# A change to a kernel

A Trainium2 kernel in raw Bass. Each change is traced through the code before it is run; then its result is given, and at the end why.

## The inputs

From the reference program:

~~~python
kernel_name = 'mk_gnn_resnorm_d4_gnn_r16_a645b5'
~~~

The reference program's inputs, by name, type and shape:

~~~text
x: float32 [3125, 64]
src: int32 [100000]
dst: int32 [100000]
edge_attr_4: float32 [100000, 4]
edge_type_9: int32 [100000]
node_vec: float32 [3125]
L0_gnn_Wq: float32 [64, 64]
L0_gnn_bq: float32 [64]
L0_gnn_Wk: float32 [64, 64]
L0_gnn_bk: float32 [64]
L0_gnn_Wv: float32 [64, 64]
L0_gnn_bv: float32 [64]
L0_gnn_Wo: float32 [64, 64]
L0_gnn_bo: float32 [64]
L0_gnn_Wf: float32 [64, 64]
L0_gnn_bf: float32 [64]
L0_gnn_gamma: float32 [64]
L0_gnn_beta: float32 [64]
L1_gnn_W: float32 [64, 64]
L1_gnn_We: float32 [3, 64]
L1_gnn_be: float32 [64]
L1_gnn_Wpre: float32 [192, 64]
L1_gnn_bpre: float32 [64]
L1_gnn_Wpost: float32 [832, 64]
L1_gnn_bpost: float32 [64]
L1_gnn_Wih: float32 [64, 192]
L1_gnn_bih: float32 [192]
L1_gnn_Whh: float32 [64, 192]
L1_gnn_bhh: float32 [192]
L2_gnn_W1a: float32 [64, 128]
L2_gnn_b1a: float32 [128]
L2_gnn_W1b: float32 [128, 128]
L2_gnn_b1b: float32 [128]
L2_gnn_W2a: float32 [128, 128]
L2_gnn_b2a: float32 [128]
L2_gnn_W2b: float32 [128, 128]
L2_gnn_b2b: float32 [128]
L2_gnn_Wlin: float32 [128, 64]
L2_gnn_blin: float32 [64]
L3_gnn_weights: float32 [3, 18, 64, 64]
L3_gnn_biases: float32 [3, 18, 64]
~~~

## The kernel

This version passes the check below. Parts that the changes do not touch are left out, as marked.

~~~python
from contextlib import ExitStack, nullcontext
import concourse.bass as bass
from concourse import mybir
F32 = mybir.dt.float32
BF16 = mybir.dt.bfloat16
I32 = mybir.dt.int32
I16 = mybir.dt.int16
U8 = mybir.dt.uint8
ALU = mybir.AluOpType
ACT = mybir.ActivationFunctionType
X_AXIS = mybir.AxisListType.X
P = 128
N, E, C, R = 3125, 100000, 64, 9
NB = 25
NP = NB * P
NV = N // NB
HEADS, HD = 4, 16
SLOTS = 16
REC = 6
EP, EW = 80, 1250
ROW = 125
NROW = E // ROW
NSTAGE = 2
STEPS = 6400
SP_ = STEPS // P
HI = 25
GW = 512
DIGITS = (0, 3, 8, 11, 16, 19, 22)
BINS = 64
BIG = 1.0e30
EPS = 1e-5
KV = 2 * C + 3
LREC = 8 * SLOTS
GBUF = SLOTS * KV
OWN = 3 * C + 3
GROUPS = [list(range(g, min(g + 4, NB))) for g in range(0, NB, 4)]
PARTS = [(0, 17), (17, 25)]
PAIRS = [list(range(g, min(g + 2, NB))) for g in range(0, NB, 2)]
def build(nc, a, out):
    dram = lambda name, shape, dt=F32: nc.dram_tensor(name, shape, dt, kind="Internal").ap()
# ... lines 41 to 56 left out
    with ExitStack() as ctx:
        sb = lambda name, shape, dt=F32: ctx.enter_context(nc.sbuf_tensor(name, shape, dt))
        sem = lambda name: ctx.enter_context(nc.semaphore(name))
        arena = sb("arena", [P, 26600])
        def at(off, parts, *shape, dt=F32):
            n = 1
            for s in shape:
                n *= s
            v = arena[0:parts, off:off + n]
            if dt != F32:
                v = v.bitcast(dt)
            if len(shape) == 2:
                v = v.rearrange("p (a b) -> p a b", b=shape[1])
            if len(shape) == 3:
                v = v.rearrange("p (a b c) -> p a b c", b=shape[1], c=shape[2])
            return v
# ... lines 73 to 88 left out
        G = [at(0, P, SLOTS, KV), at(GBUF, P, SLOTS, KV)]
# ... lines 90 to 124 left out
        sumL3 = at(23700, P, NB, C)
        T1 = sb("T1", [P, NP])
        T2 = sb("T2", [P, NP])
        xN = sb("xN", [P, NB, C])
# ... lines 129 to 140 left out
        codes = sb("codes", [P, NB, 3])
        identB = sb("identB", [P, P], BF16)
        masks = [sb(f"mask{u}", [P, SLOTS])[:] for u in range(2)]
        lin = [sb(f"lin{u}", [P, 8, SLOTS]) for u in range(2)]
        row_of = [lin[u][:, 0].bitcast(I32) for u in range(2)]
        ewm, relation, neg, pos = ([lin[u][:, k] for u in range(2)] for k in (1, 2, 3, 4))
        eam = [lin[u][:, 5:8].rearrange("p k s -> p (k s)").rearrange("p (s k) -> p s k", k=3) for u in range(2)]
        eaT = [sb(f"eaT{u}", [3 * SLOTS, P])[:] for u in range(2)]
        Wslots = sb("Wslots", [3 * SLOTS, SLOTS, C])
        WeR = sb("WeR", [C, SLOTS, 3])
        score = [sb(f"score{u}", [P, SLOTS, HEADS]) for u in range(2)]
        expd = [sb(f"expd{u}", [P, SLOTS, HEADS]) for u in range(2)]
        red = sb("red", [P, 2 * C + 4])
        rel_off = sb("rel_off", [P, R, SLOTS])
        negrel = sb("negrel", [P, R])
        oh_lo = sb("oh_lo", [ROW, 2, 4, P], BF16)
        oh_hi = sb("oh_hi", [ROW, 2, 4, NB * R], BF16)
        part = sb("hist_part", [ROW, NROW])[:]
        code = sb("hist_code", [ROW, NROW])[:]
        htyp = at(22650, ROW, NROW, dt=I32)
        zerosb = sb("zerosb", [P, GW], BF16)
        edge_sums = sb("edge_sums", [P, 3, NB])
        ident = sb("ident", [P, P])
        nodeI = sb("nodeI", [P, NB], I32)
        nodeF = sb("nodeF", [P, NB])
        slotI = sb("slotI", [P, SLOTS], I32)
        slotF = sb("slotF", [P, SLOTS])
        relI = sb("relI", [P, R], I32)
        laneI = sb("laneI", [P, P], I16)
        codeI = sb("codeI", [P, NB * R], I16)
        gI = sb("gI", [P, SP_], I32)
        gF = sb("gF", [P, SP_])
        triU = sb("triU", [P, P])
        binI = sb("binI", [P, BINS + 1], I32)
# ... lines 175 to 217 left out
        tp = ctx.enter_context(nc.psum_tensor("tp", [P, 2, 512], F32))
        mm = ctx.enter_context(nc.psum_tensor("mm", [P, 2, 512], F32))
        l3 = ctx.enter_context(nc.psum_tensor("l3", [P, 3, 512], F32))
        hist = ctx.enter_context(nc.psum_tensor("hist", [P, 512], F32))
# ... lines 222 to 244 left out
        hist_in, hist_oh, hist_mm, hist_done, hist_out = (
            sem(n) for n in ("hist_in", "hist_oh", "hist_mm", "hist_done", "hist_out"))
# ... lines 247 to 280 left out
            def __init__(self, name, windows):
                if windows:
                    self.win_ready = sem(name + "_win_ready")
                    self.rec_landed = [sem(f"{name}_rec_landed{u}") for u in range(2)]
                    self.rec_used = sem(name + "_rec_used")
                self.rows_landed = [sem(f"{name}_rows_landed{u}") for u in range(2)]
                self.free = sem(name + "_free")
        LOOP0, LOOP1, LOOP2, LOOP3 = (Gather(f"loop{n}", n != 1) for n in range(4))
        block = ctx.enter_context(nc.Block())
        NCONST = 13
        NW = 42
        TP_H1 = 8 * len(GROUPS)
        MM_MLP = [1 + k * len(GROUPS) + 3 * len(PAIRS) for k in (3, 5)]
# ... lines 294 to 304 left out
        WMAX = 64 * (NB - 1) + 32 + SLOTS
# ... lines 306 to 319 left out
        S = lambda k: small[:, k, :]
        SI = lambda k: smallI[:, k, :]
        def bc(ap2, n):
            return ap2.unsqueeze(2).to_broadcast([ap2.shape[0], ap2.shape[1], n])
        def bm(ap2, n):
            return ap2.unsqueeze(1).to_broadcast([ap2.shape[0], n, ap2.shape[1]])
        @block.sync
        def _(sp):
# ... lines 328 to 330 left out
            dst_rows = a["dst"].rearrange("(p n) -> p n", p=EP)
            dma(dst_next[0:EP - 1], dst_rows[1:, 0:1], allow_slow_non_contiguous=True).then_inc(edges_in, 16)
            dma(dst_next[EP - 1:], dst_rows[EP - 1:, EW - 1:]).then_inc(edges_in, 16)
            dma(src_sb, a["src"].rearrange("(p n) -> p n", p=EP)).then_inc(edges_in, 16)
# ... lines 335 to 341 left out
            with sp.If(flag > 0):
                with sp.Fori(0, EP // 2) as i:
                    for u in range(2):
                        sp.wait_ge(chunk_used, 2 * i + u + 1)
                        dma(chunk[u], dst_rows[bass.ds(2 * i + u, 1)].to_broadcast([P, EW])).then_inc(chunk_in[u], 16)
                sp.wait_ge(counts_done, 1)
                dma(ptr_tab.rearrange("(p b) -> p b", b=NB), S(START_)).then_inc(ptr_set, 16)
# ... lines 349 to 355 left out
            sp.wait_ge(tmin_out, 16)
            dma(tminB, row(tmin_tab).to_broadcast([P, NROW])).then_inc(tmin_in, 16)
            sp.wait_ge(rec_built, 1)
            dma(rec_tab[0:E, :].rearrange("(p n) c -> p n c", p=EP), rec_sb).then_inc(rec_out, 16)
# ... lines 360 to 365 left out
            sp.wait_ge(plan_done, RANKS)
            dma(hsrc, a["src"].rearrange("(p n) -> p n", p=ROW)).then_inc(hist_in, 16)
            dma(htyp, a["edge_type_9"].rearrange("(p n) -> p n", p=ROW)).then_inc(hist_in, 16)
            sp.wait_ge(plan_done, CODES)
            dma(kv_rows[:, :, 2 * C:], codes[:]).then_inc(codes_out, 16)
# ... lines 371 to 385 left out
            def lin_rows(i, u):
                return lin_tab[u][bass.ds(i, 1)].rearrange("a p n -> (a p) n")
            def load_index(i, u):
                dma(lin[u][:, 0], lin_rows(i, u)[:, 0:SLOTS]).then_inc(index_in[u], 16)
            def load_attrs(i, u):
                dma(lin[u][:, 1:].rearrange("p k s -> p (k s)"), lin_rows(i, u)[:, SLOTS:]).then_inc(attrs_in[u], 16)
# ... lines 392 to 398 left out
            def load_step(i, u):
                sp.wait_ge(index_used, 2 * i + u + 1)
                load_index(i + 1, u)
                sp.wait_ge(hmin_ready, 2 * i + u + 2)
                load_attrs(i + 1, u)
            with sp.Fori(0, HI) as i:
                sp.wait_ge(pack_split, i + 1)
                dma(pack_sb, at_pack[bass.ds(i, 1)].rearrange("a p n -> (a p) n")).then_inc(pack_in, 16)
                for u in range(2):
                    load_step(i, u)
# ... lines 409 to 423 left out
        def _(pool):
# ... lines 425 to 428 left out
            pool.iota(laneI[:], pattern=[[1, P]], base=0, channel_multiplier=0,
                      allow_small_or_imprecise_dtypes=True).then_inc(consts, 1)
            pool.iota(codeI[:], pattern=[[1, NB * R]], base=0, channel_multiplier=0,
                      allow_small_or_imprecise_dtypes=True).then_inc(consts, 1)
            pool.memset(ident[:], 0.0)
            pool.memset(ones[:], 1.0).then_inc(consts, 1)
# ... lines 435 to 450 left out
            def gather(dst, table, index):
                return pool.indirect_dma_start(dst, None, table, offs(ap=index, axis=0))
            def scatter(table, index, src, **kw):
                return pool.indirect_dma_start(table, offs(ap=index, axis=0), src, None, **kw)
            pool.wait_ge(unsorted_known, 1)
            flag = pool.value_load(unsorted[0:1, 0:1], min_val=0, max_val=1)
            with pool.If(flag > 0):
# ... lines 458 to 462 left out
                with pool.Fori(0, EW) as i:
# ... lines 464 to 467 left out
                    pool.sem_inc(pool_steps, 1)
                    scatter(ptr_rows, ptr_i, next_f[0:EP], bounds_check=NP - 1, oob_is_err=False).then_inc(sort_out, 16)
                    scatter(sorted_dst, pos_i, colD).then_inc(sort_out, 16)
                    scatter(sorted_rec, pos_i, recC).then_inc(sort_out, 16)
# ... lines 472 to 476 left out
            pool.iota(colI, pattern=[[1, GW]], base=0, channel_multiplier=0,
                      allow_small_or_imprecise_dtypes=True).then_inc(col_ready, 1)
            pool.wait_ge(w_spread, 1)
            pool.affine_select(out=Wslots[:], in_=Wslots[:], compare_op=ALU.is_ge, fill=0.0, base=0,
# ... lines 481 to 543 left out
            for b in range(NB):
                pool.wait_ge(final_done, 1 + sum(hi <= b for _, hi in PARTS))
                scatter(out, infoR[:, b, 0:1], sumL3[:, b], bounds_check=N - 1, oob_is_err=False).then_inc(
                    final_out, 16)
            pool.wait_ge(final_out, 16 * NB)
        @block.tensor
        def _(pe):
            ring = {"tp": 0, "mm": 0}
            def transpose_group(aps):
                k = ring["tp"]
                if k >= 2:
                    pe.wait_ge(tp_evac, k - 1)
                for j, ap in enumerate(aps):
                    last = pe.transpose(tp[0:ap.shape[1], k % 2, j * P:(j + 1) * P], ap, ident[:])
                last.then_inc(tp_full, 1)
                ring["tp"] = k + 1
            def transpose_all(src, w=None):
                for g in GROUPS:
                    transpose_group([src(b) for b in g])
                pe.wait_ge(tp_evac, ring["tp"])
            def product_group(parts):
                k = ring["mm"]
                if k >= 2:
                    pe.wait_ge(mm_evac, k - 1)
                for rows, cols, terms in parts:
                    for t, (l, r) in enumerate(terms):
                        last = pe.matmul(mm[0:rows, k % 2, cols[0]:cols[1]], l, r,
                                         start=(t == 0), stop=(t == len(terms) - 1))
                last.then_inc(mm_full, 1)
                ring["mm"] = k + 1
            cols = lambda b: slice(b * P, (b + 1) * P)
            pe.wait_ge(consts, NCONST)
            pe.wait_ge(descents_found, 1)
            pe.matmul(l3[:, 2, 0:2], ones[0:EP, :], descents, start=True, stop=True).then_inc(descents_summed, 1)
            pe.wait_ge(unsorted_known, 1)
            flag = pe.value_load(unsorted[0:1, 0:1], min_val=0, max_val=1)
            with pe.If(flag > 0):
                with pe.Fori(0, EW) as i:
                    pe.wait_ge(column_ready, i + 1)
                    pe.matmul(l3[:, 2, 0:P], colF.to_broadcast([P, P]), ident[:], start=True, stop=True).then_inc(
                        column_spread, 1)
            pe.wait_ge(consts, NCONST)
# ... lines 586 to 597 left out
            pe.wait_ge(plan_done, STARTS)
            pe.matmul(l3[0:P - 1, 1, 0:1], ident[:, 1:P], S(START_)[:, 0:1], start=True, stop=True).then_inc(
                plan_sums, 1)
            pe.wait_ge(plan_done, BINNED)
            pe.matmul(l3[:, 2, 0:BINS], triU[:], own_bin[:], start=True, stop=False)
            pe.matmul(l3[:, 2, 0:BINS], ones[:], reach[:, 1:], start=False, stop=True).then_inc(plan_sums, 1)
            pe.wait_ge(plan_done, MAXIMA)
            pe.transpose(l3[0:NB, 0, 0:P], S(BLKMAX_), ident[:]).then_inc(plan_sums, 1)
            pe.wait_ge(plan_done, ROUNDS)
            pe.matmul(l3[:, 1, 0:NB], bcast[:, 0], triI[:], start=True, stop=True)
            pe.matmul(l3[:, 1, NB:2 * NB], bcast[:, 0], triE[:], start=True, stop=True)
            pe.matmul(l3[:, 1, 2 * NB:3 * NB], bcast[:, 1], ident[0:NB, 0:NB], start=True, stop=True).then_inc(
                plan_sums, 1)
            def clear_counts():
                pe.matmul(l3[:, 0, :], zerosb[:, 0:P], zerosb[:], start=True, stop=True)
            def count_slots(hot):
                for j in range(4):
                    last = pe.matmul(l3[:, 0, :], identB[:], hot[:, j], start=False, stop=True, skip_group_check=True)
                return last
            def transpose_counts(done):
                pe.wait_ge(at_ready, done)
                pe.wait_ge(a_copied, done)
                for c in range(GW // P):
                    last = pe.transpose(tp[:, 0, c * P:(c + 1) * P], packed[:, c * P:(c + 1) * P], ident[:])
                last.then_inc(at_full, 1)
            pe.wait_ge(tp_evac, ring["tp"])
            pe.wait_ge(mm_evac, ring["mm"])
            pe.wait_ge(steps_in, 16)
            pe.wait_ge(oh_ready, 1)
            pe.wait_ge(hist_oh, 1)
            pe.matmul(hist[:, 0:NB * R], zerosb[:, 0:P], zerosb[:, 0:NB * R], start=True, stop=True)
            clear_counts()
            def count_types(g):
                for q in range(2):
                    pe.wait_ge(hist_oh, 2 * g + q + 2)
                    for j in range(4):
                        last = pe.matmul(hist[:, 0:NB * R], oh_lo[:, q, j], oh_hi[:, q, j],
                                         start=False, stop=True, skip_group_check=True)
                    last.then_inc(hist_mm, 1)
            pe.matmul(wsum[1], zerosb[:, 0:P], zerosb[:, 0:C + HEADS], start=True, stop=True)
            pe.drain().then_inc(weighted_sums, 1)
            pe.drain().then_inc(at_full, 1)
            pairs = pe.value_load(totI[0:1, 0:1], min_val=HI + 1, max_val=STEPS // 2 - 8)
            def step0(i, u, with_hist):
                if True:
                    word = pe.value_load(stepW[0:1, bass.ds(2 * i + u, 1)], min_val=0, max_val=WMAX)
                    new = word & 32
                    pe.wait_ge(ohA_ready, 2 * i + u + 1)
                    count_slots(onehotA).then_inc(ohA_summed, 1)
                    with pe.If(new > 0):
                        pe.wait_ge(a_copied, finished(word))
                        clear_counts()
                    for q in range(3):
                        pe.wait_ge(oh_ready, 6 * i + 3 * u + q + 2)
                        count_slots(onehot[:, (u + q) % 2]).then_inc(oh_summed, 1)
                    pe.wait_ge(weighted_ready, 2 * i + u + 1)
                    for s in range(SLOTS):
                        last = pe.matmul(wsum[u], ident[:], weighted[u][:, s], start=(s == 0), stop=(s == SLOTS - 1))
                    last.then_inc(weighted_sums, 1)
                    with pe.If(new > 0):
                        transpose_counts(finished(word))
                    if with_hist:
                        count_types(2 * i + u)
            with pe.Fori(0, HI) as i:
                for u in range(2):
                    step0(i, u, True)
            with pe.Fori(HI, pairs) as i:
                for u in range(2):
                    step0(i, u, False)
            pe.wait_ge(ohA_ready, 2 * pairs + 1)
            count_slots(onehotA).then_inc(ohA_summed, 1)
            transpose_counts(NB)
            pe.wait_ge(at_ready, NB + 1)
            pe.wait_ge(sums_done, WV)
            transpose_all(lambda b: sR[:, b])
            pe.wait_ge(ones_back, 1)
            for g in GROUPS:
                product_group([(P, (C * j, C * (j + 1)), [(T1[0:C + 1, cols(b)], Wo[:])])
                               for j, b in enumerate(g)])
            pe.wait_ge(x_done, X1)
            transpose_all(lambda b: x1R[:, b])
            for g in GROUPS:
                product_group([(C, (0, P * len(g)), [(W1[:], T2[0:C, g[0] * P:(g[-1] + 1) * P])])])
            pe.wait_ge(mm_evac, ring["mm"])
            for pair in PAIRS:
                product_group([(P, (4 * C * j, 4 * C * j + 3 * C), [(T1[0:C + 1, cols(b)], Wabm[:])])
                               for j, b in enumerate(pair)])
            def step1(i, u, with_hist):
                pe.wait_ge(attrs_in[u], 16 * (i + 1))
                pe.matmul(tp[0:3 * SLOTS, u, 0:P], eam[u].rearrange("p s k -> p (s k)"), ident[:],
                          start=True, stop=True).then_inc(attrsT_full, 1)
                pe.wait_ge(attrsT_ready, 2 * i + u + 1)
                pe.wait_ge(h_ready, 2 * i + u + 1)
                for j in range(2):
                    last = pe.matmul(mm[:, j, :], eaT[u], Wslots[:, 8 * j:8 * j + 8].rearrange("p s c -> p (s c)"),
                                     start=True, stop=True)
                last.then_inc(edge_terms, 1)
                if with_hist:
                    count_types(2 * i + u + 2 * HI)
                pe.wait_ge(sq_ready, 2 * i + u + 1)
                pe.wait_ge(sums_used, 2 * i + u + 1)
                for s in range(SLOTS):
                    last = pe.matmul(l3[:, u, 0:2 * C + R], ident[:], hh[u][:, s], start=(s == 0), stop=(s == SLOTS - 1))
                last.then_inc(sums_full, 1)
            pe.wait_ge(mm_evac, ring["mm"])
            pe.wait_ge(w_diag, 1)
            pe.matmul(l3[:, 1, 0:2 * C + R], zerosb[:, 0:P], zerosb[:, 0:2 * C + R], start=True, stop=True).then_inc(
                sums_full, 1)
            pairs = pe.value_load(totI[0:1, 0:1], min_val=HI + 1, max_val=STEPS // 2 - 8)
            with pe.Fori(0, HI) as i:
                for u in range(2):
                    step1(i, u, True)
            with pe.Fori(HI, pairs) as i:
                for u in range(2):
                    step1(i, u, False)
            pe.wait_ge(edges_counted, 1)
            pe.matmul(l3[:, 2, 0:1], ones[:], totF[:, 0:1], start=True, stop=True).then_inc(edges_known, 1)
            pe.wait_ge(sums_done, AGG)
            for h in range(2):
# ... lines 717 to 719 left out
            for g in GROUPS:
                product_group([(P, (P * j, P * (j + 1)),
                                [(aggT[h][:, cols(b)], Wagg[:, h].rearrange("p a c -> p (a c)")) for h in range(2)])
                               for j, b in enumerate(g)])
            pe.wait_ge(sums_done, OUT)
            transpose_all(lambda b: sR[:, b])
            for pair in PAIRS:
                parts = []
# ... lines 728 to 734 left out
            def mlp(Wa, Wb, src, rows):
                transpose_all(src)
                for g in GROUPS:
                    product_group([(P, (0, P * len(g)), [(Wa[:], T1[0:rows, g[0] * P:(g[-1] + 1) * P])])])
                first = ring["mm"] - len(GROUPS)
                for n, g in enumerate(GROUPS):
                    pe.wait_ge(mm_evac, first + n + 1)
                    product_group([(P, (0, P * len(g)), [(Wb[:], T2[:, g[0] * P:(g[-1] + 1) * P])])])
                pe.wait_ge(mm_evac, ring["mm"])
            def conv(c, parts):
# ... lines 745 to 747 left out
                with pe.Fori(0, 5) as i:
                    for k in range(5):
                        pe.wait_ge(at_in[k], 16 * (i + 5 * c + 1))
                        pe.wait_ge(conv_evac, 5 * i + (k + 25 * c + 1))
                        for t in range(NB):
                            last = pe.matmul(conv_banks[k][:, 0:w], atL[k][:, cols(t)],
                                             parts[:, t].rearrange("p k c -> p (k c)"),
                                             start=(t == 0), stop=(t == NB - 1))
                        last.then_inc(conv_full, 1)
            pe.wait_ge(x_done, X2)
            big = pe.value_load(totI[0:1, 2:3], min_val=0, max_val=1)
# ... lines 759 to 771 left out
            for b in range(NB):
# ... lines 773 to 775 left out
                for j in range(3):
                    last = pe.matmul(rel_banks[b % 2][j][:, 0:6 * C], T1[0:C + 1, cols(b)],
                                     Wrel[:, 6 * j:6 * j + 6].rearrange("k r n -> k (r n)"), start=True, stop=True)
                last.then_inc(l3_full, 1)
        @block.scalar
        def _(act):
            row = lambda v: v.rearrange("(a n) -> a n", a=1)
            ring = {"tp": 0, "mm": 0, "q": 0}
            def copy_transposed(dst, n, width):
                k = ring["tp"]
                act.wait_ge(tp_full, k + 1)
                act.activation(dst, tp[0:width, k % 2, 0:n], ACT.Copy).then_inc(tp_evac, 1)
                ring["tp"] = k + 1
            def copy_all(dst, width):
                for g in GROUPS:
                    copy_transposed(dst[0:width, g[0] * P:(g[-1] + 1) * P], P * len(g), width)
            def asked():
                act.wait_ge(act_q, ring["q"] + 1)
                ring["q"] += 1
            n = 0
            def w(dst, src):
                nonlocal n
                act.dma_start(dst, src).then_inc(w_in, 16)
                n += 1
# ... lines 800 to 832 left out
            def copy_counts(done):
                act.wait_ge(at_full, done)
                act.activation(packed, l3[:, 0, :], ACT.Copy).then_inc(a_copied, 1)
            def copy_tiles(done):
                act.wait_ge(at_out, 16 * done)
                act.wait_ge(at_full, done + 1)
                act.activation(atS, tp[:, 0, :], ACT.Copy).then_inc(at_ready, 1)
# ... lines 840 to 843 left out
            with act.Fori(0, pairs) as i:
                for u in range(2):
# ... lines 846 to 857 left out
                    for j in range(0, 4, 2):
# ... lines 859 to 865 left out
                        if j == 0:
                            act.drain()
                    last.then_inc(ohA_ready, 1)
                    with act.If(new > 0):
                        copy_tiles(finished(word))
# ... lines 871 to 874 left out
            def std(lo=0, hi=NB):
                asked()
                act.activation(S(STD_)[:, lo:hi], S(VAR_)[:, lo:hi], ACT.Sqrt, bias=epsb[:], scale=1.0 / C).then_inc(
                    act_r, 1)
# ... lines 879 to 882 left out
            def unpack(i):
                act.wait_ge(pack_split, i + 2)
                act.wait_ge(at_stored, 16 * (i + 1))
                sums = lambda k: edge_sums[:, k, bass.ds(i, 1)]
                act.activation(a_un3[:, 0], digits_of(even_sb)[:, 0:3], ACT.Copy, accum_out=sums(0))
                act.activation(a_un3[:, 1], digits_of(odd_sb)[:, 0:3], ACT.Copy, accum_out=sums(1))
                act.activation(a_un[:, 6 * GW:], digits_of(top_sb)[:, 0], ACT.Copy, accum_out=sums(2))
                act.drain().then_inc(pack_cast, 1)
                act.dma_start(at_tab[bass.ds(i, 1)].rearrange("a p n -> (a p) n"), a_un).then_inc(at_stored, 16)
            def step1(i, u, with_unpack):
                if True:
# ... lines 894 to 902 left out
                    for dst, bias, ready in ((hmax[u], neg[u], hmax_ready), (hmin[u], pos[u], hmin_ready)):
                        for s in range(SLOTS):
                            last = act.activation(dst[:, s], hh[u][:, s, 0:C], ACT.Identity, bias=bias[:, s:s + 1])
                        last.then_inc(ready, 1)
                if with_unpack:
                    unpack(i)
# ... lines 909 to 943 left out
            for lo, hi, b in ((lo, hi, b) for lo, hi in PARTS for b in range(lo, hi)):
# ... lines 945 to 947 left out
                for k in range(6):
                    r = 12 + k
                    last = act.activation(prodL3[b % 2][:, r * C:(r + 1) * C], rel_banks[b % 2][2][:, k * C:(k + 1) * C],
                                          ACT.Copy, scale=cntR[:, b].rearrange("p a r -> p (a r)")[:, r:r + 1])
                last.then_inc(l3_usedA, 1)
                if b == hi - 1:
                    std(lo, hi)
        @block.vector
        def _(dve):
# ... lines 957 to 959 left out
            def mm_take(fn):
                k = ring["mm"]
                dve.wait_ge(mm_full, k + 1)
                fn(mm[:, k % 2]).then_inc(mm_evac, 1)
                ring["mm"] = k + 1
            def ask(ins):
                ins.then_inc(act_q, 1)
                ring["q"] += 1
                dve.wait_ge(act_r, ring["q"])
# ... lines 969 to 992 left out
            def build_records():
                dve.tensor_copy(rec_sb[:, :, 0], src_sb)
                dve.tensor_copy(rec_sb[:, :, 5], typ_sb)
                dve.tensor_copy(rec_sb[:, :, 1:5], attr_sb.bitcast(I32))
                d()
# ... lines 998 to 1021 left out
                def load_column(i):
                    dve.tensor_copy(colD, dst_sb[:, bass.ds(i, 1)])
                    dve.tensor_copy(colF[0:EP], dst_sb[:, bass.ds(i, 1)])
                    dve.tensor_copy(recC.unsqueeze(1), rec_sb[:, bass.ds(i, 1), :])
                    d().then_inc(column_ready, 1)
# ... lines 1027 to 1053 left out
            d().then_inc(dst_final, 1)
            dve.tensor_copy(tmin_small, dst_sb[:, 0:EW:ROW]).then_inc(tmin_cast, 1)
            with dve.If(flag < 1):
                build_records()
# ... lines 1058 to 1087 left out
            dve.tensor_copy(edgeB[:].rearrange("p a c -> p (a c)"), mm[:, ring["mm"] % 2, 0:4 * C])
            dve.tensor_copy(Wslots[:], bm(mm[0:3 * SLOTS, ring["mm"] % 2, 5 * C:6 * C], SLOTS)).then_inc(w_spread, 1)
            ts(lsum[:, 1:2], mm[:, ring["mm"] % 2, 4 * C:4 * C + 1], 1.0 / N, None, op0=ALU.mult).then_inc(mm_evac, 1)
            ring["mm"] += 1
# ... lines 1092 to 1098 left out
            d()
            stt(out=S(START_), in0=S(K_), scalar=float(ROW), in1=S(CNT_), op0=ALU.mult, op1=ALU.add).then_inc(plan_done, 1)
            dve.memset(S(DEG_), 0.0)
            tt(earlier, bc(binF[:, 0:NB], NB), bm(binF[:, 0:NB], NB), ALU.is_gt)
# ... lines 1103 to 1148 left out
            d()
            stt(out=SI(3), in0=SI(4), scalar=float(NB), in1=SI(2), op0=ALU.mult, op1=ALU.add).then_inc(plan_done, 1)
            d()
            dve.tensor_copy(codes[:, :, 2], SI(3))
# ... lines 1153 to 1207 left out
            d()
            tt(ind3, bc(gF[:], NB), bm(lastN[:], SP_), ALU.is_equal)
            ts(tabF[:, 1], tabF[:, 1], fval[:, 0, 0:1], None, op0=ALU.add)
            d()
            tt(indw, ind3, bm(spare[:], SP_), ALU.mult)
            d()
            red_(tabL[:], indw, X_AXIS, ALU.add)
            d()
            tt(tabF[:, 1], tabF[:, 1], tabL[:], ALU.subtract)
            d()
            ts(tabF[:, 0], tabF[:, 0], float(NB - 1), 64.0, op0=ALU.min, op1=ALU.mult)
            d()
            ts(tabF[:, 1], tabF[:, 1], 0.0, float(SLOTS), op0=ALU.max, op1=ALU.min)
            stt(out=tabF[:, 0], in0=tabF[:, 2], scalar=32.0, in1=tabF[:, 0], op0=ALU.mult, op1=ALU.add)
            d()
            tt(tabI[:], tabF[:, 0], tabF[:, 1], ALU.add)
            d().then_inc(plan_done, 1)
            dve.wait_ge(rec_out, 32)
            for u in range(2):
                dve.memset(G[u], 0.0)
            dve.wait_ge(hist_in, 32)
            ts(hsrc_q, hsrc, 5243.0, None, op0=ALU.mult)
            d()
            ts(hsrc_q, hsrc_q, 17, None, op0=ALU.logical_shift_right)
            d()
            dve.tensor_copy(part, hsrc_q)
            d()
            stt(out=code, in0=part, scalar=-float(NB), in1=hsrc, op0=ALU.mult, op1=ALU.add)
            d()
            stt(out=code, in0=code, scalar=float(R), in1=htyp, op0=ALU.mult, op1=ALU.add)
            d().then_inc(hist_oh, 1)
            dve.memset(onehotA, 0.0)
            dve.wait_ge(info_in, 16)
            dve.tensor_copy(S(PTR_), infoR[:, :, 1])
            dve.tensor_copy(S(END_), infoR[:, :, 2])
            d()
            tt(S(DEGR_), S(END_), S(PTR_), ALU.subtract)
            d()
            dve.tensor_copy(S(REM_), S(DEGR_))
            dve.memset(accV, 0.0)
            d()
            landed = [dve.alloc_register(f"rows_expected{u}") for u in range(2)]
            before = dve.alloc_register("word_before")
            word = [dve.alloc_register(f"word{u}") for u in range(2)]
            ahead = [dve.alloc_register(f"word_ahead{u}") for u in range(2)]
            block_in = lambda reg: nc.s_assert_within(dve.snap(reg) >> 6, 0, NB - 1)
            def load_word(reg, g):
                w = dve.value_load(stepW[0:1, bass.ds(g, 1)], min_val=0, max_val=WMAX)
                dve.reg_mov(reg, dve.snap(w))
            def expect_rows(u):
                left = dve.snap(word[u]) & 31
                dve.reg_add(landed[u], landed[u], dve.snap(left * 16))
            def wait_rows(L, u):
                dve.wait_ge(L.rows_landed[u], dve.snap(landed[u]))
            def prepare_step(g, u):
                load_word(ahead[u], g + 2)
                expect_rows(u)
            def end_step(u):
                dve.reg_mov(before, word[u])
                dve.reg_mov(word[u], ahead[u])
            def begin_loop(L, windows=True):
                dve.reg_mov(before, 0)
                for u in range(2):
                    dve.reg_mov(landed[u], 0)
                    load_word(word[u], u)
                    if windows:
                        next_window(L, u, block_in(word[u]))
                prepare_step(0, 0)
                if windows:
                    d().then_inc(L.rec_used, 1)
                d().then_inc(L.free, 2)
            def next_window(L, u, blk):
                p_ = small[:, PTR_, bass.ds(blk, 1)]
                ts(win[u][:], p_, float(E), None, op0=ALU.min)
                d()
                tt(p_, p_, small[:, PER_, bass.ds(blk, 1)], ALU.add)
                d().then_inc(L.win_ready, 1)
            def step_head(L, i, u):
                blk = block_in(word[u])
                dve.wait_ge(L.rec_landed[u], 16 * (i + 1))
                next_window(L, u, block_in(ahead[u]))
                r_ = small[:, REM_, bass.ds(blk, 1)]
                stt(out=masks[u], in0=slotF[:], scalar=r_, in1=slotOK[:, bass.ds(blk, 1), :].rearrange("p a s -> p (a s)"),
                    op0=ALU.is_lt, op1=ALU.mult)
                d()
                tt(r_, r_, small[:, PER_, bass.ds(blk, 1)], ALU.subtract)
                return blk
            def reset_loop():
                dve.tensor_copy(S(PTR_), infoR[:, :, 1])
                dve.tensor_copy(S(REM_), S(DEGR_))
            dve.wait_ge(steps_in, 16)
            dve.wait_ge(own_in, 16)
            begin_loop(LOOP0)
            for u in range(2):
                d().then_inc(lin_out[u], 16)
            dve.wait_ge(steps_in, 16)
            dve.wait_ge(col_ready, 1)
            d().then_inc(hist_mm, 2)
            d().then_inc(oh_summed, 2)
            d().then_inc(ohA_ready, 1)
            d().then_inc(oh_ready, 1)
            def type_hots(g, t):
                for q in range(2):
                    dve.wait_ge(hist_mm, 2 * g + q + 1)
                    cols = bass.ds(t + 4 * q, 4)
                    tt(oh_lo[:, q], bm(laneI[0:ROW], 4), bc(part[:, cols], P), ALU.is_equal)
                    tt(oh_hi[:, q], bm(codeI[0:ROW], 4), bc(code[:, cols], NB * R), ALU.is_equal).then_inc(hist_oh, 1)
            def step0(i, u, with_hist):
                blk = step_head(LOOP0, i, u)
                wait_rows(LOOP0, u)
                q_ = ownR[:, bass.ds(blk, 1), 0:C].to_broadcast([P, SLOTS, C])
                tt(prod[:, :, 0:C], G[u][:, :, 0:C], q_, ALU.mult)
                prepare_step(2 * i + u + 1, 1 - u)
                d()
                red_(score[u][:], prod[:, :, 0:C].rearrange("p s (h c) -> p s h c", h=HEADS), X_AXIS, ALU.add)
                d()
                ts(score[u][:], score[u][:], -40.0, 40.0, op0=ALU.max, op1=ALU.min).then_inc(score_ready, 1)
                tt(digit[u], G[u][:, :, 2 * C + 1], masks[u], ALU.mult)
                dve.wait_ge(lin_out[u], 16 * (i + 1))
                ea = rec[u][:].bitcast(F32)
                dve.tensor_copy(row_of[u], G[u][:, :, 2 * C + 2])
                tt(ewm[u], ea[:, :, 4], masks[u], ALU.mult)
                stt(out=relation[u], in0=rec[u][:, :, 5], scalar=1.0, in1=masks[u], op0=ALU.add, op1=ALU.mult)
                ts(neg[u], masks[u], 1.0, BIG, op0=ALU.subtract, op1=ALU.mult)
                ts(pos[u], masks[u], 1.0, -BIG, op0=ALU.subtract, op1=ALU.mult)
                ts(negcode[u], G[u][:, SLOTS - 4:, 2 * C], -1.0, None, op0=ALU.mult)
                d()
                ts(negdigit[u], digit[u][:, SLOTS - 4:], -1.0, None, op0=ALU.mult).then_inc(ohA_operands, 1)
                tt(eam[u], ea[:, :, 1:4], bc(ewm[u], 3), ALU.mult).then_inc(LOOP0.rec_used, 1)
                d().then_inc(lin_ready, 1)
                for q in range(3):
                    dve.wait_ge(oh_summed, 6 * i + 3 * u + q + 1)
                    for j in range(4):
                        s = 4 * q + j
                        last = ts(onehot[:, (u + q) % 2, j], colI, G[u][:, s, 2 * C:2 * C + 1], digit[u][:, s:s + 1],
                                  op0=ALU.is_equal, op1=ALU.mult)
                    last.then_inc(oh_ready, 1)
                if with_hist:
                    type_hots(2 * i + u, 8 * (2 * i + u))
                dve.wait_ge(exp_ready, 2 * i + u + 1)
                e_ = weighted[u][:, :, C:C + HEADS]
                tt(e_, expd[u][:], bc(masks[u], HEADS), ALU.mult)
                add_weighted(2 * i + u, 1 - u)
                d()
                tt(weighted[u][:, :, 0:C].rearrange("p s (h c) -> p s h c", h=HEADS),
                   G[u][:, :, C:2 * C].rearrange("p s (h c) -> p s h c", h=HEADS),
                   e_.unsqueeze(3).to_broadcast([P, SLOTS, HEADS, HD]), ALU.mult).then_inc(weighted_ready, 1)
                end_step(u)
                d().then_inc(LOOP0.free, 1)
            def add_weighted(g, u):
                dve.wait_ge(weighted_sums, g + 1)
                v_ = accV[:, bass.ds(block_in(before), 1), :]
                tt(v_, v_, wsum[u].unsqueeze(1), ALU.add)
            pairs = dve.value_load(totI[0:1, 0:1], min_val=HI + 1, max_val=STEPS // 2 - 8)
            with dve.Fori(0, HI) as i:
                for u in range(2):
                    step0(i, u, True)
            with dve.Fori(HI, pairs) as i:
                for u in range(2):
                    step0(i, u, False)
            dve.wait_ge(LOOP0.rec_landed[0], 16 * (pairs + 1))
            add_weighted(2 * pairs, 1)
            d()
            dve.wait_ge(at_full, NB + 1)
            dve.wait_ge(at_out, 16 * (NB + 1))
            flat3 = lambda ap: ap.rearrange("p b c -> p (b c)")
            scr = prod.rearrange("p s c -> p (s c)")[:, 0:NB * C].rearrange("p (b c) -> p b c", c=C)
            def layernorm(dst, src, lo=0, hi=NB):
# ... lines 1376 to 1401 left out
            for g in GROUPS:
                n = len(g)
                mm_take(lambda bank: tt(own(1)[:, g[0]:g[-1] + 1], own(1)[:, g[0]:g[-1] + 1],
                                        bank[:, 0:C * n].rearrange("p (b c) -> p b c", c=C), ALU.add))
            d()
            dve.tensor_copy(x1R[:], own(1))
            d()
            layernorm(x1R[:], x1R[:])
            tt(x1R[:], x1R[:], bm(rowsB[:, 0], NB), ALU.mult)
            d()
            tt(x1R[:], x1R[:], bm(rowsB[:, 1], NB), ALU.add)
            d()
            tt(x1R[:], x1R[:], own(1), ALU.add)
# ... lines 1415 to 1419 left out
            for g in GROUPS:
                n = P * len(g)
                mm_take(lambda bank: dve.tensor_copy(T1[0:C, g[0] * P:g[0] * P + n], bank[0:C, 0:n]))
            for pair in PAIRS:
                k = ring["mm"]
                dve.wait_ge(mm_full, k + 1)
                s = slice(pair[0], pair[-1] + 1)
                v = mm[:, k % 2].rearrange("p (b c) -> p b c", c=4 * C)[:, 0:len(pair)]
                tt(aR[:, s], v[:, :, 0:C], bm(edgeB[:, 0], len(pair)), ALU.add)
                dve.tensor_copy(sR[:, s], v[:, :, C:2 * C]).then_inc(ab_done, 1)
                dve.tensor_copy(mpR[:, s], v[:, :, 2 * C:3 * C]).then_inc(mm_evac, 1)
                ring["mm"] += 1
            dve.memset(accMx, -BIG)
            dve.memset(accMn, BIG)
            dve.memset(accS, 0.0)
            begin_loop(LOOP1, windows=False)
            dve.memset(hmax[1], -BIG)
            dve.memset(hmin[1], BIG)
            d().then_inc(hmax_ready, 1)
            d().then_inc(hmin_ready, 1)
            d().then_inc(pack_split, 1)
            d().then_inc(pack_cast, 1)
            d().then_inc(at_stored, 16)
            d().then_inc(h_ready, 1)
            d().then_inc(sums_used, 1)
            def add_step(g, u):
                blk = block_in(before)
                row_of = lambda acc: acc[:, bass.ds(blk, 1), :]
                dve.wait_ge(sums_full, g + 1)
                v_ = row_of(accS)
                tt(v_, v_, l3[:, u:u + 1, 0:2 * C], ALU.add)
# ... lines 1451 to 1459 left out
                v_ = row_of(accMn)
                tt(v_, v_, red[:, C:2 * C].unsqueeze(1), ALU.min)
            def step1(i, u, with_hist):
                blk = block_in(word[u])
                h = hh[u][:, :, 0:C]
                wait_rows(LOOP1, u)
                tt(h, G1[u], aR[:, bass.ds(blk, 1), :].to_broadcast([P, SLOTS, C]), ALU.add).then_inc(index_used, 1)
                dve.wait_ge(attrs_in[u], 16 * (i + 1))
                prepare_step(2 * i + u + 1, 1 - u)
                d().then_inc(LOOP1.free, 1)
                tt(h, h, bc(ewm[u], C), ALU.mult)
                d()
                dve.wait_ge(edge_terms, 2 * i + u + 1)
                tt(h, h, mm[:].rearrange("p a (s c) -> p (a s) c", c=C), ALU.add).then_inc(h_ready, 1)
                if with_hist:
                    type_hots(2 * i + u + 2 * HI, 8 * (2 * i + u) + 16 * HI)
                if with_hist and u == 0:
                    dve.wait_ge(pack_in, 16 * (i + 1))
                    dve.wait_ge(pack_cast, i + 1)
                    ts(even_sb, pack_sb, 0x070707, None, op0=ALU.bitwise_and)
                    ts(odd_sb, pack_sb, 3, 0x071F1F, op0=ALU.logical_shift_right, op1=ALU.bitwise_and)
                    ts(top_sb, pack_sb[:, 0:P], 22, 3, op0=ALU.logical_shift_right, op1=ALU.bitwise_and)
                    d().then_inc(pack_split, 1)
                add_step(2 * i + u, 1 - u)
                end_step(u)
            with dve.Fori(0, HI) as i:
                for u in range(2):
                    step1(i, u, True)
            with dve.Fori(HI, pairs) as i:
                for u in range(2):
                    step1(i, u, False)
            d()
            add_step(2 * pairs, 1)
            dve.wait_ge(pack_cast, NB + 1)
            red_(totF[:, 0:1], edge_sums[:].rearrange("p k b -> p (k b)"), X_AXIS, ALU.add)
            d().then_inc(edges_counted, 1)
            dve.wait_ge(hist_mm, 8 * HI + 2)
            dve.tensor_copy(histo[:], hist[:, 0:NB * R]).then_inc(hist_done, 1)
            ts(S(HAS_), S(DEGR_), 0.0, None, op0=ALU.is_gt)
            ts(S(LOGD_), S(DEGR_), 1.0, None, op0=ALU.max)
            d()
            dve.reciprocal(S(SAFE_), S(LOGD_))
            dve.reciprocal(lsum[:, 0:1], lsum[:, 1:2])
            ask(d())
            ts(S(RATIO_), S(LOGD_), lsum[:, 0:1], None, op0=ALU.mult)
            tt(accS1, accS1, bc(S(SAFE_), C), ALU.mult)
            tt(accS2, accS2, bc(S(SAFE_), C), ALU.mult)
            d()
            tt(scr, accS1, accS1, ALU.mult)
            d()
            tt(accS2, accS2, scr, ALU.subtract)
            d()
            ts(accS2, accS2, 0.0, None, op0=ALU.max)
            ask(d())
            for dst, src in ((0, accS1), (1, accMn), (2, accMx)):
                tt(agg[:, :, dst], src, bm(rowsB[:, 2], NB), ALU.add)
            d()
            for dst in range(3):
                tt(agg[:, :, dst], agg[:, :, dst], bc(S(HAS_), C), ALU.mult)
            d().then_inc(sums_done, 1)
            dve.wait_ge(edges_known, 1)
            ts(totI[:, 2:3], l3[:, 2, 0:1], float(E), None, op0=ALU.is_lt)
            dve.wait_ge(at_stored, 16 * (NB + 1))
            dve.memset(T1[C:C + 1], 1.0)
            for g in GROUPS:
                k = ring["mm"]
# ... lines 1526 to 1528 left out
                tt(mpR[:, s], mpR[:, s], v[:, :, 0:C], ALU.add)
                tt(sR[:, s], v[:, :, C:2 * C], bc(S(RATIO_)[:, s], C), ALU.mult).then_inc(mm_evac, 1)
                ring["mm"] += 1
            d()
# ... lines 1533 to 1556 left out
            def sum_loop(L, buf, acc, w):
# ... lines 1558 to 1562 left out
                with dve.Fori(0, pairs) as i:
                    for u in range(2):
                        blk = step_head(L, i, u)
                        wait_rows(L, u)
                        tt(prod[:, :, 0:w], buf[u], bc(masks[u], w), ALU.mult).then_inc(L.rec_used, 1)
                        prepare_step(2 * i + u + 1, 1 - u)
                        d()
# ... lines 1570 to 1632 left out
            for lo, hi, b in ((lo, hi, b) for lo, hi in PARTS for b in range(lo, hi)):
                dve.wait_ge(l3_full, b + 1)
                for j in range(2):
                    last = tt(prodL3[b % 2][:, 6 * C * j:6 * C * (j + 1)].rearrange("p (r c) -> p r c", c=C),
                              rel_banks[b % 2][j][:, 0:6 * C].rearrange("p (r c) -> p r c", c=C),
                              bc(cnts[:, b, 6 * j:6 * j + 6], C), ALU.mult)
                last.then_inc(l3_used, 1)
                d()
                dve.wait_ge(l3_usedA, b + 1)
# ... lines 1642 to 1652 left out
INPUTS = ["x", "src", "dst", "edge_attr_4", "edge_type_9", "node_vec",
# ... lines 1654 to 1657 left out
def kernel(**inputs):
# ... lines 1659 to 1664 left out
    for name in INPUTS:
        v = np.ascontiguousarray(inputs[name])
        arrays["in_" + name] = v
        args[name] = nc.dram_tensor("in_" + name, v.shape, mb.dt.from_np(v.dtype), kind="ExternalInput").ap()
    out = nc.dram_tensor("out_0", (N, C), mb.dt.float32, kind="ExternalOutput").ap()
# ... lines 1670 to 1673 left out
~~~

## The check

Each version is built for the chip and then run in the instruction-level simulator with its race detector on. The run must end, and the outputs must be finite and agree with the reference within bounds. A version can fail by a data race, a semaphore race, a deadlock, NaN or inf, wrong values, a read of memory that it has not written, or a refusal by the build. The simulator fills memory that was never written with NaN and refuses most reads of bytes that still belong to an earlier tile.

## Change 1, to the kernel above

~~~diff
--- before.py
+++ after.py
@@ -153,10 +153,16 @@
         red = sb("red", [P, 2 * C + 4])
         rel_off = sb("rel_off", [P, R, SLOTS])
         negrel = sb("negrel", [P, R])
-        oh_lo = sb("oh_lo", [ROW, 2, 4, P], BF16)
-        oh_hi = sb("oh_hi", [ROW, 2, 4, NB * R], BF16)
-        part = sb("hist_part", [ROW, NROW])[:]
-        code = sb("hist_code", [ROW, NROW])[:]
+        oh_lo = sb("oh_lo", [ROW, 2, P, 8], BF16)
+        hots = lambda v: v[0:ROW].bitcast(BF16).rearrange("p (c j) -> p c j", j=8)
+        oh_hi = [[hots(T1[:, 1024 + 900 * u:1924 + 900 * u]) for u in range(2)],
+                 [hots(arena[:, o:o + 900]) for o in (1120, 25400)]]
+        lane_of = [hots(arena[:, o:o + 512]) for o in (22860, 12768)]
+        code_of = [hots(arena[:, o:o + 900]) for o in (20474, 3140)]
+        part = at(24000, ROW, NROW)
+        code = at(24800, ROW, NROW)
+        partB = sb("hist_part", [ROW, NROW], BF16)[:]
+        codeB = sb("hist_code", [ROW, NROW], BF16)[:]
         htyp = at(22650, ROW, NROW, dt=I32)
         zerosb = sb("zerosb", [P, GW], BF16)
         edge_sums = sb("edge_sums", [P, 3, NB])
@@ -627,13 +633,12 @@
             pe.wait_ge(hist_oh, 1)
             pe.matmul(hist[:, 0:NB * R], zerosb[:, 0:P], zerosb[:, 0:NB * R], start=True, stop=True)
             clear_counts()
-            def count_types(g):
-                for q in range(2):
-                    pe.wait_ge(hist_oh, 2 * g + q + 2)
-                    for j in range(4):
-                        last = pe.matmul(hist[:, 0:NB * R], oh_lo[:, q, j], oh_hi[:, q, j],
-                                         start=False, stop=True, skip_group_check=True)
-                    last.then_inc(hist_mm, 1)
+            def count_types(n, g, u):
+                pe.wait_ge(hist_oh, g + 2)
+                for j in range(8):
+                    last = pe.matmul(hist[:, 0:NB * R], oh_lo[:, u, :, j], oh_hi[n][u][:, :, j],
+                                     start=False, stop=True, skip_group_check=True)
+                last.then_inc(hist_mm, 1)
             pe.matmul(wsum[1], zerosb[:, 0:P], zerosb[:, 0:C + HEADS], start=True, stop=True)
             pe.drain().then_inc(weighted_sums, 1)
             pe.drain().then_inc(at_full, 1)
@@ -657,7 +662,7 @@
                     with pe.If(new > 0):
                         transpose_counts(finished(word))
                     if with_hist:
-                        count_types(2 * i + u)
+                        count_types(0, 2 * i + u, u)
             with pe.Fori(0, HI) as i:
                 for u in range(2):
                     step0(i, u, True)
@@ -693,7 +698,7 @@
                                      start=True, stop=True)
                 last.then_inc(edge_terms, 1)
                 if with_hist:
-                    count_types(2 * i + u + 2 * HI)
+                    count_types(1, 2 * i + u + 2 * HI, u)
                 pe.wait_ge(sq_ready, 2 * i + u + 1)
                 pe.wait_ge(sums_used, 2 * i + u + 1)
                 for s in range(SLOTS):
@@ -1234,7 +1239,10 @@
             d()
             stt(out=code, in0=part, scalar=-float(NB), in1=hsrc, op0=ALU.mult, op1=ALU.add)
             d()
-            stt(out=code, in0=code, scalar=float(R), in1=htyp, op0=ALU.mult, op1=ALU.add)
+            stt(out=codeB, in0=code, scalar=float(R), in1=htyp, op0=ALU.mult, op1=ALU.add)
+            dve.tensor_copy(partB, part)
+            dve.tensor_copy(lane_of[0], bc(laneI[0:ROW], 8))
+            dve.tensor_copy(code_of[0], bc(codeI[0:ROW], 8))
             d().then_inc(hist_oh, 1)
             dve.memset(onehotA, 0.0)
             dve.wait_ge(info_in, 16)
@@ -1306,12 +1314,11 @@
             d().then_inc(oh_summed, 2)
             d().then_inc(ohA_ready, 1)
             d().then_inc(oh_ready, 1)
-            def type_hots(g, t):
-                for q in range(2):
-                    dve.wait_ge(hist_mm, 2 * g + q + 1)
-                    cols = bass.ds(t + 4 * q, 4)
-                    tt(oh_lo[:, q], bm(laneI[0:ROW], 4), bc(part[:, cols], P), ALU.is_equal)
-                    tt(oh_hi[:, q], bm(codeI[0:ROW], 4), bc(code[:, cols], NB * R), ALU.is_equal).then_inc(hist_oh, 1)
+            def type_hots(n, g, t, u):
+                dve.wait_ge(hist_mm, g + 1)
+                cols = bass.ds(t, 8)
+                tt(oh_lo[:, u], lane_of[n], bm(partB[:, cols], P), ALU.is_equal)
+                tt(oh_hi[n][u], code_of[n], bm(codeB[:, cols], NB * R), ALU.is_equal).then_inc(hist_oh, 1)
             def step0(i, u, with_hist):
                 blk = step_head(LOOP0, i, u)
                 wait_rows(LOOP0, u)
@@ -1343,7 +1350,7 @@
                                   op0=ALU.is_equal, op1=ALU.mult)
                     last.then_inc(oh_ready, 1)
                 if with_hist:
-                    type_hots(2 * i + u, 8 * (2 * i + u))
+                    type_hots(0, 2 * i + u, 8 * (2 * i + u), u)
                 dve.wait_ge(exp_ready, 2 * i + u + 1)
                 e_ = weighted[u][:, :, C:C + HEADS]
                 tt(e_, expd[u][:], bc(masks[u], HEADS), ALU.mult)
@@ -1432,6 +1439,8 @@
             dve.memset(accMx, -BIG)
             dve.memset(accMn, BIG)
             dve.memset(accS, 0.0)
+            dve.tensor_copy(lane_of[1], bc(laneI[0:ROW], 8))
+            dve.tensor_copy(code_of[1], bc(codeI[0:ROW], 8))
             begin_loop(LOOP1, windows=False)
             dve.memset(hmax[1], -BIG)
             dve.memset(hmin[1], BIG)
@@ -1472,7 +1481,7 @@
                 dve.wait_ge(edge_terms, 2 * i + u + 1)
                 tt(h, h, mm[:].rearrange("p a (s c) -> p (a s) c", c=C), ALU.add).then_inc(h_ready, 1)
                 if with_hist:
-                    type_hots(2 * i + u + 2 * HI, 8 * (2 * i + u) + 16 * HI)
+                    type_hots(1, 2 * i + u + 2 * HI, 8 * (2 * i + u) + 16 * HI, u)
                 if with_hist and u == 0:
                     dve.wait_ge(pack_in, 16 * (i + 1))
                     dve.wait_ge(pack_cast, i + 1)
@@ -1493,7 +1502,7 @@
             dve.wait_ge(pack_cast, NB + 1)
             red_(totF[:, 0:1], edge_sums[:].rearrange("p k b -> p (k b)"), X_AXIS, ALU.add)
             d().then_inc(edges_counted, 1)
-            dve.wait_ge(hist_mm, 8 * HI + 2)
+            dve.wait_ge(hist_mm, 4 * HI + 2)
             dve.tensor_copy(histo[:], hist[:, 0:NB * R]).then_inc(hist_done, 1)
             ts(S(HAS_), S(DEGR_), 0.0, None, op0=ALU.is_gt)
             ts(S(LOGD_), S(DEGR_), 1.0, None, op0=ALU.max)
~~~

### Trace

1. Inventory, in diff order.
 - Buffers: `oh_lo` becomes [ROW, 2, P, 8] BF16. `oh_hi` becomes four views: T1 words 1024–1924 and 1924–2824, and arena 1120–2020 and 25400–26300.
 - `lane_of` is arena 22860–23372 and 12768–13280. `code_of` is arena 20474–21374 and 3140–4040. `part` is arena 24000–24800 and `code` 24800–25600. `partB` and `codeB` are new BF16 tensors.
 - PE: `count_types(n, g, u)` has one wait on `hist_oh`, eight matmuls and one `hist_mm` increment. Two call sites change.
 - DVE setup: `codeB`, `partB`, `lane_of[0]` and `code_of[0]` are written before the first `hist_oh`.
 - DVE: `type_hots(n, g, t, u)` waits once and increments once. Two call sites change, two copies fill `lane_of[1]` and `code_of[1]`, and the final wait becomes `4 * HI + 2`.

2. Shapes. `hots` takes 900 fp32 words, which is 1800 bf16 = 225 × 8, and NB·R is 225. It takes 512 words as 1024 bf16 = 128 × 8. `bc(laneI[0:ROW], 8)` is [125,128,8] and `bm(partB[:, cols], P)` is [125,128,8]. `codeI` gives [125,225,8]. T1 is 3200 wide and 2824 fits; the arena is 26600 and 26300 fits. All shapes agree. SBUF use shrinks: `oh_lo` goes from 1024 to 2048 bf16, while the old `oh_hi` (1800 bf16) and two 800-word fp32 tensors become two 800-element bf16 tensors.

3. Do the values survive bf16? `part` is src·5243 >> 17, which is src/25, at most 124. `code` is (src mod 25)·9 + type, at most 24·9 + 8 = 224. Lanes reach 127 and codes 224. All integers up to 256 are exact in bf16, so `is_equal` is exact. The product of 0/1 values accumulates in fp32 PSUM. No value is altered.

4. `hist_oh` by hand. Setup gives 1. `type_hots` g=0 gives 2, and PE waits `g + 2` = 2. At g=1 both sides have 3. At g=49, the last of loop 0, 51 is reached and waited for. Loop 1 starts at g=50 with 52 and ends at 2·24+1+50 = 99 with 101. Each wait names exactly its group's increment.

5. `hist_mm` by hand. `d().then_inc(hist_mm, 2)` gives 2. g=0 waits 1 and g=1 waits 2, both met. g=2 waits 3, which is PE's g=0, the last reader of slot u=0. g=50 waits 51, which is PE's g=48, again the last reader of `oh_lo` slot 0. Total groups are 4·25 = 100, so the final value is 102 = `4 * HI + 2`. Producer and consumer leave two slots between them, and no cycle of waits appears: DVE posts the hots before waiting for `exp_ready`, and PE counts after its weighted sums, as at the old call sites.

6. Coverage. `bass.ds(t, 8)` starts at 0 and steps by 8. Loop 0 ends at 392–400. Loop 1 starts at 400 and ends at 8·49+400 = 792, so it stops at 800 = NROW. Each column is counted once. Is one increment after two `tt` instructions enough? It sits on the later DVE instruction of a strict FIFO queue, as the old pair had it.

7. Matmul operands. `oh_lo[:, u, :, j]` is [125,128] with a step of 8 elements, and the moving side is [125,225] with step 8. The partition comes from dim 0, the steps are short, and the output is 225 fp32 columns inside the `hist` bank. A 16-byte step costs speed only. The bank was cleared with `start=True`, and later matmuls accumulate.

8. `lane_of[0]` against `htyp`. `htyp` covers 22650–23450, so the copy to 22860–23372 overwrites it. Its last reader is the `stt` that writes `codeB`, two DVE instructions earlier, with no `d()` between. Could the write overtake the read? This is write-after-read on one FIFO engine, and `tensor_copy(partB, part)` lies between. The Trainium skill's VectorE page puts the same-engine danger in reading a result too soon; here the elements are consumed before the later instruction runs. No stale read arises. `codeB`, `partB`, `lane_of[0]` and `code_of[0]` are all followed by `d()` before any use.

9. Are `part` and `code` disjoint from their sources? 24000–25600 lies clear of `htyp`. The offset of `hsrc` is in a left-out line, so that overlap cannot be checked. `sumL3` at 23700 overlaps, but its printed use is in the last phase.

10. T1 in loop 0. Do PE reads race with T1's reuse? The last loop-0 reads are g=49. After the loop DVE waits `weighted_sums` for 2·pairs+1. `pairs` is at least HI+1, so that matmul follows count g=49 on PE, and matmuls complete in program order. ACT's T1 copies wait on `tp_full` from later transposes. Both are ordered.

11. Row C of T1. Rows 0–124 are overwritten in words 1024–2824, including row 64, which must hold ones for `T1[0:C + 1, cols(b)]` with `Wo`. PE waits `ones_back` before that product, so the row is restored, but the memset and its width are left out. The printed later one, `dve.memset(T1[C:C + 1], 1.0)`, covers the whole row. The C rows above come from the new transposes. Nothing printed shows a partial restoration.

12. Loop 1 aliases. `G[0]` is 0–2096 and `G[1]` is 2096–4192. If `G1` reuses their heads with 1024 words each, it takes 0–1024 and 2096–3120, clear of 1120–2020 and 3140–4040; its definition is left out. Loop 0's G reads end before these writes on DVE, and `begin_loop(LOOP1)` drains before LOOP1's gathers get `free`. The wait `at_stored` before the T1 memset suggests that the unpack buffer sits in T1 during loop 1, which fits moving `oh_hi[1]` off T1. `code` at 24800–25600 is dead when 25400 is reused.

13. Loop 0's table lifetimes. `lane_of[0]` and `code_of[0]` must stay whole from setup to g=49. Printed writers in that span include `memset(onehotA)`, PTR/END copies and `memset(accV)`, which go to regions whose offsets are unprinted. No printed line touches 20474–21374 or 22860–23372 then. The old `part` and `code` need no longer life, since the bf16 copies are separate tensors.

14. Weighing. Counts, coverage, exactness and shapes all agree. The riskiest new access is `oh_hi[0]` in T1, closed against later T1 writes by DVE's `weighted_sums` wait of 2·pairs+1 and, for ACT's copies, by `tp_full`. What remains is an unseen arena overlap or a narrow restoration of the ones row, which would show as a race or wrong values. The forecast is a pass.

Verdict before the run: it passes the check (chance of passing: 75 in 100).

### Result

The version failed with a data race.

~~~text
RaceCondition: Single-core race (core 0)
WRITE(arena) without proper synchronization with prior op READ(arena) which is DVE instruction #187, but this WRITE is only synchronized with DVE instructions through #186.
Prior Instruction I-5511 : DVE TensorScalarPtr out=[dt.bfloat16@hist_code_set:[[800, 125], [1, 800]]] in=[dt.float32@arena_set+24800:[[26600, 125], [1, 800]], 9, dt.int32@arena_set+22650:[[26600, 125], [1, 800]]] op0=AluOpType.mult reverse0=False op1=AluOpType.add reverse1=False apply_transpose=False is_tensor_scalar_addr=False is_scalar_tensor_tensor=True is_tensor_tensor_scan=False negate_second_output=False 
Current Instruction I-5513 : DVE TensorCopy out=[dt.bfloat16@arena_set+45720:[[53200, 125], [1, 1024]]] in=[dt.int16@laneI_set:[[128, 125], [1, 128], [0, 8]]] 
~~~

## Trying a fix

Step 8 found this pair and wrongly cleared it. I-5511, DVE #187, reads `htyp` at 22650; I-5513 writes `lane_of[0]` at bf16 offset 45720, word 22860, synchronized only through #186. FIFO order does not satisfy the detector; a drain must separate them.

~~~diff
--- before.py
+++ after.py
@@ -1242,4 +1242,5 @@
             stt(out=codeB, in0=code, scalar=float(R), in1=htyp, op0=ALU.mult, op1=ALU.add)
             dve.tensor_copy(partB, part)
+            d()
             dve.tensor_copy(lane_of[0], bc(laneI[0:ROW], 8))
             dve.tensor_copy(code_of[0], bc(codeI[0:ROW], 8))
~~~

The new `d()` follows both `codeB` and `partB`, so the read of `htyp` has finished before `lane_of[0]` is written. It adds no semaphore count and no space, and the later `d()` still publishes all four tables. `code_of[0]` also comes after the drain. The remaining risk is an arena or T1 overlap with a left-out line in either loop, hidden so far because the run stopped here; the printed counts hold. Chance of passing: 82 in 100.

The patched version passed the check.

The run confirms that the added `d()` closes the reported race and that no later failure was hidden; the patched version was not run on a chip. The patch cures the missing order, keeps the overlap and gives up nothing of the change. "a drain must separate them" is too strong: a DVE wait on a semaphore raised by the `stt` would also order the pair. That `d()` is a drain is likely but inferred from its use, because its definition is left out.

## Why change 1 failed

Here the check wants a write over bytes that an earlier DVE compute instruction reads to stand behind a synchronization point; that comes from the race message. Before the change, the `stt` was the last printed step before the `d()`, and no table was copied onto `htyp`.

Whether a chip would be harmed is unclear. The Trainium skill's PSUM page calls the VectorE queue strict FIFO. Its VectorE page warns of a read-after-write, the opposite order.

The trace in hindsight. Step 8 went wrong. It found the exact pair, computed the overlap and noted that no `d()` stood between. It then closed the case with "write-after-read on one FIFO engine" and an intervening instruction.

The skill page's danger is a read that comes too soon after a write. That warning gives no licence for the reverse order. The step also answered a question about silicon, although the check includes a race detector.

The printed code gave the hint. Dependent DVE steps in this setup block are separated by `d()`, for instance around each write of `code`, and the new copy onto a live input had none. Step 14 then named T1 as the riskiest access and left this overlap out of its weighing. Its remaining risk, "an unseen arena overlap", pointed away from an overlap already printed and measured. The counts in steps 4 to 6 stand on recount, and the patched version passed with them unchanged.

To carry over. When a change places a new buffer over arena words that an earlier DVE instruction reads, look, between that read and the first new write, for a `d()` or for a wait on a semaphore that shows the read has finished. For this race detector, one engine's program order and an unrelated instruction in between did not count.
